# Expert-block buffers (list entries, gathered rows, weights, biases, transposed activations) moved from rotating pool tags to fixed tiles picked by block number

A Trainium2 kernel in Tile, reviewed for correctness before it was run.

## The reference

~~~python
import numpy as np
import jax
import jax.numpy as jnp
def _softmax(x, axis=-1):
    return jax.nn.softmax(x, axis=axis)
def _gelu(x):
    return jax.nn.gelu(x, approximate=True)
def _silu(x):
    return jax.nn.silu(x)
def _sigmoid(x):
    return jax.nn.sigmoid(x)
def _layernorm(x, axis=-1, eps=1e-05):
    m = jnp.mean(x, axis=axis, keepdims=True)
    v = jnp.var(x, axis=axis, keepdims=True)
    return (x - m) / jnp.sqrt(v + eps)
def _scatter_add(tgt, idx, src, axis=0):
    return tgt.at[idx].add(src)
def _segment_sum(src, seg, n):
    return jax.ops.segment_sum(src, seg, n)
kernel_name = 'mk_adaln_d1_jaxref_r4_f00bca'
def setup_inputs(seed: int=0):
    np.random.seed(seed)
    _w = jnp.asarray
    def _L0_attn_setup():
        import jax, jax.numpy as jnp
        import numpy as np
        EPS = 1e-08
        def _combine(c1, c2):
            a1, b1 = c1
            a2, b2 = c2
            return (a1 * a2, a2 * b1 + b2)
        key = jax.random.key(seed)
        ks = jax.random.split(key, 5)
        B, S, D = (4, 512, 256)
        H = 2 * D
        x = jax.random.normal(ks[0], (B, S, D), dtype=jnp.float32)
        rms_scale = jnp.ones((D,), dtype=jnp.float32)
        split_scale = jax.random.uniform(ks[1], (D,), dtype=jnp.float32)
        W_K = jax.random.normal(ks[2], (D, H), dtype=jnp.float32) * D ** (-0.5)
        W_ugg = jax.random.normal(ks[3], (D, 3 * H), dtype=jnp.float32) * D ** (-0.5)
        W_out = jax.random.normal(ks[4], (H, D), dtype=jnp.float32) * H ** (-0.5)
        return {'x': x, 'rms_scale': rms_scale, 'split_scale': split_scale, 'W_K': W_K, 'W_ugg': W_ugg, 'W_out': W_out}
    _L0_attn_in = _L0_attn_setup()
    def _L0_ffn_setup():
        import jax, jax.numpy as jnp
        import numpy as np
        N_EMBED = 256
        FFN_HIDDEN = 1024
        NUM_EXPERTS = 8
        TOP_K = 2
        key = jax.random.key(seed)
        ks = jax.random.split(key, 8)
        d, f, E = (N_EMBED, FFN_HIDDEN, NUM_EXPERTS)
        s_d = 1.0 / np.sqrt(d)
        s_f = 1.0 / np.sqrt(f)
        return {'x': jax.random.normal(ks[0], (2, 512, d), dtype=jnp.float32), 'Wg': jax.random.uniform(ks[1], (d, E), jnp.float32, -s_d, s_d), 'bg': jax.random.uniform(ks[2], (E,), jnp.float32, -s_d, s_d), 'W1': jax.random.uniform(ks[3], (E, d, f), jnp.float32, -s_d, s_d), 'b1': jax.random.uniform(ks[4], (E, f), jnp.float32, -s_d, s_d), 'W2': jax.random.uniform(ks[5], (E, f, d), jnp.float32, -s_f, s_f), 'b2': jax.random.uniform(ks[6], (E, d), jnp.float32, -s_f, s_f)}
    _L0_ffn_in = _L0_ffn_setup()
    _L0_c = _w((lambda *s: np.random.randn(*s).astype(np.float32) * 0.05)(4, 256))
    _L0_wmod = _w((lambda *s: np.random.randn(*s).astype(np.float32) * 0.05)(256, 6 * 256) * 256 ** (-0.5))
    _d = {'L0_attn_x': _L0_attn_in['x'], 'L0_attn_rms_scale': _L0_attn_in['rms_scale'], 'L0_attn_split_scale': _L0_attn_in['split_scale'], 'L0_attn_W_K': _L0_attn_in['W_K'], 'L0_attn_W_ugg': _L0_attn_in['W_ugg'], 'L0_attn_W_out': _L0_attn_in['W_out'], 'L0_ffn_Wg': _L0_ffn_in['Wg'], 'L0_ffn_bg': _L0_ffn_in['bg'], 'L0_ffn_W1': _L0_ffn_in['W1'], 'L0_ffn_b1': _L0_ffn_in['b1'], 'L0_ffn_W2': _L0_ffn_in['W2'], 'L0_ffn_b2': _L0_ffn_in['b2'], 'L0_c': _L0_c, 'L0_wmod': _L0_wmod}
    _x0 = _d['L0_attn_x']
    _d['L0_attn_x'] = jax.random.normal(jax.random.fold_in(jax.random.key(seed), 1), (4, 1024, 256), dtype=_x0.dtype)
    del _x0
    return _d
def reference(L0_attn_x, L0_attn_rms_scale, L0_attn_split_scale, L0_attn_W_K, L0_attn_W_ugg, L0_attn_W_out, L0_ffn_Wg, L0_ffn_bg, L0_ffn_W1, L0_ffn_b1, L0_ffn_W2, L0_ffn_b2, L0_c, L0_wmod):
    def _L0_attn_ref(x, rms_scale, split_scale, W_K, W_ugg, W_out):
        import jax, jax.numpy as jnp
        import numpy as np
        EPS = 1e-08
        def _combine(c1, c2):
            a1, b1 = c1
            a2, b2 = c2
            return (a1 * a2, a2 * b1 + b2)
        B, S, D = x.shape
        residual = x
        norm = jnp.linalg.norm(x, axis=-1, keepdims=True) * D ** (-0.5)
        xn = rms_scale * x / (norm + EPS) * split_scale
        K = jax.nn.sigmoid(xn @ W_K)
        u, g_in, g_out = jnp.split(xn @ W_ugg, 3, axis=-1)
        u = u * jax.nn.sigmoid(g_in) * (1.0 - K)
        g_out = jax.nn.sigmoid(g_out)
        Kshift = jnp.concatenate([jnp.zeros_like(K[:, :1]), K[:, :-1]], axis=1)
        _, outputs = jax.lax.associative_scan(_combine, (Kshift, u), axis=1)
        y = outputs * g_out @ W_out
        return y + residual
    def _L0_ffn_ref(x, Wg, bg, W1, b1, W2, b2):
        import jax, jax.numpy as jnp
        import numpy as np
        N_EMBED = 256
        FFN_HIDDEN = 1024
        NUM_EXPERTS = 8
        TOP_K = 2
        gate_scores = jax.nn.softmax(x @ Wg + bg, axis=-1)
        topk_scores, topk_idx = jax.lax.top_k(gate_scores, TOP_K)
        topk_scores = topk_scores / (jnp.sum(topk_scores, axis=-1, keepdims=True) + 1e-08)
        onehot = jax.nn.one_hot(topk_idx, NUM_EXPERTS, dtype=x.dtype)
        combine_w = jnp.einsum('bsk,bske->bse', topk_scores, onehot)
        output = jnp.zeros_like(x)
        for e in range(NUM_EXPERTS):
            h = jax.nn.gelu(x @ W1[e] + b1[e])
            y = h @ W2[e] + b2[e]
            output = output + y * combine_w[..., e:e + 1]
        return output
    x = L0_attn_x
    mod = (_silu(L0_c) @ L0_wmod).reshape(L0_c.shape[0], 6, 1, -1)
    sa, ca, ga, sb, cb, gb = (mod[:, 0], mod[:, 1], mod[:, 2], mod[:, 3], mod[:, 4], mod[:, 5])
    ga = (2 * (ga >= 0) - 1) * jnp.maximum(jnp.abs(ga), 0.25)
    gb = (2 * (gb >= 0) - 1) * jnp.maximum(jnp.abs(gb), 0.25)
    h = _layernorm(x, axis=-1) * (1 + ca) + sa
    x = x + ga * _L0_attn_ref(h, L0_attn_rms_scale, L0_attn_split_scale, L0_attn_W_K, L0_attn_W_ugg, L0_attn_W_out)
    h = _layernorm(x, axis=-1) * (1 + cb) + sb
    x = x + gb * _L0_ffn_ref(h, L0_ffn_Wg, L0_ffn_bg, L0_ffn_W1, L0_ffn_b1, L0_ffn_W2, L0_ffn_b2)
    return x
_drawn_inputs = setup_inputs
def setup_inputs(seed=0):
    import zlib
    import numpy as np
    out = dict(_drawn_inputs(seed))
    spreads = {'L0_attn_rms_scale': (1.0, 0.6)}
    factors = {'L0_attn_split_scale': 4.433,
     'L0_attn_W_K': 8.0,
     'L0_ffn_bg': 8.0,
     'L0_ffn_b1': 25.42,
     'L0_ffn_b2': 8.0}
    for name, (base, spread) in spreads.items():
        noise = np.random.default_rng([zlib.crc32(name.encode()), seed]).standard_normal(out[name].shape)
        drawn = base * np.exp(spread * noise) if base else spread * noise
        out[name] = jnp.asarray(drawn.astype(out[name].dtype))
    for name, factor in factors.items():
        out[name] = (out[name] * factor).astype(out[name].dtype)
    return out
~~~

## The kernel before

This version deadlocked:

~~~text
DeadlockException: Deadlock detected!
Tile w1_34_5564 (needed by I-5568, InstDMACopy from kernel.py::662) is waiting for a slot of tag 'w1' of pool 'weights' (bufs=2); all of that tag's slots are held by w1_32_5384, w1_33_5474.
If the tiles on a line above must be live at the same time, raise bufs= for their tag or give some of them another tag.
  line 903, in kernel: with _tile.TileContext(nc) as tc:
~~~

~~~python
from contextlib import ExitStack
import concourse.bass as bass
import concourse.tile as tile
from concourse import mybir
from concourse.bass import IndirectOffsetOnAxis, ds, ts
from concourse.masks import make_identity
from concourse._compat import with_exitstack
F32 = mybir.dt.float32
I32 = mybir.dt.int32
AF = mybir.ActivationFunctionType
ALU = mybir.AluOpType
AX = mybir.AxisListType
PSUM = bass.MemoryType.PSUM
SP = mybir.EngineType.SP
@with_exitstack
def tile_adaln_block(
    ctx: ExitStack,
    tc: tile.TileContext,
    x: bass.AP,
    rms_scale: bass.AP,
    split_scale: bass.AP,
    W_K: bass.AP,
    W_ugg: bass.AP,
    W_out: bass.AP,
    Wg: bass.AP,
    bg: bass.AP,
    W1: bass.AP,
    b1: bass.AP,
    W2: bass.AP,
    b2: bass.AP,
    c: bass.AP,
    wmod: bass.AP,
    out: bass.AP,
):
    nc = tc.nc
    P = 128
    B, S, D = x.shape
    H = W_out.shape[0]
    E, _, F = W1.shape
    T = B * S
    KC = D // P
    HC = H // P
    FC = F // P
    NT = S // P
    TB = 512
    NB = S // TB
    NCH = T // TB
    TPB = TB // P
    TK = 256
    HK = TK // P
    LN_EPS = 1e-5
    RMS_EPS = 1e-8
    TOPK_EPS = 1e-8
    FAR = float(1 << 20)
    NJ = (2 * T + E * (TK - 1)) // TK
    BPE = T // TK
    NE = 8
    EARLY_B = 2
    assert NE <= (2 * EARLY_B * S - E * (TK - 1)) // TK
    dram = ctx.enter_context(tc.tile_pool(name="dram", bufs=1, space=bass.MemoryType.DRAM))
    hx = dram.tile([T, 2 * D], F32, tag="hx", name="hx")
    n_places = E * T + TK
    lists = dram.tile([n_places, 2], I32, tag="lists", name="lists")
    rows = dram.tile([B, 6, D], F32, tag="rows", name="rows")
    b1d = dram.tile([E, P, FC], F32, tag="b1d", name="b1d")
    out_rows = out.rearrange("b s d -> (b s) d")
    const = ctx.enter_context(tc.tile_pool(name="const", bufs=1))
    apool = ctx.enter_context(tc.tile_pool(name="attn", bufs=1))
    deep = ctx.enter_context(tc.tile_pool(name="deep", bufs=2))
    work = ctx.enter_context(tc.tile_pool(name="work", bufs=3))
    small = ctx.enter_context(tc.tile_pool(name="small", bufs=2))
    xpool = ctx.enter_context(tc.tile_pool(name="blocks", bufs=2))
    ps_tr = ctx.enter_context(tc.tile_pool(name="ps_tr", bufs=2, space=PSUM))
    ps_mm = ctx.enter_context(tc.tile_pool(name="ps_mm", bufs=4, space=PSUM))
    ps_y = ctx.enter_context(tc.tile_pool(name="ps_y", bufs=2, space=PSUM))
    order = ctx.enter_context(ExitStack())
    order.enter_context(
        tc.manual_schedule(
            engines={
                mybir.EngineType.PE, mybir.EngineType.DVE, mybir.EngineType.Pool,
                mybir.EngineType.Activation, mybir.EngineType.SP,
            }
        )
    )
    wk_sb = apool.tile([P, KC, H], F32, tag="wk", name="wk_sb")
    wu_sb = apool.tile([P, KC, 3 * H], F32, tag="wu", name="wu_sb")
    wo_sb = apool.tile([P, HC, D], F32, tag="wo", name="wo_sb")
    kts = [
        [apool.tile([P, TB + 1], F32, tag=f"kt{i}{hc}", name=f"kt{i}{hc}") for hc in range(HC)]
        for i in range(NB)
    ]
    ends = [apool.tile([P, TB], F32, tag=f"s{hc}", name=f"s{hc}") for hc in range(HC)]
    X = {}
    def load_x(c_: int, eng):
        xb = deep.tile([P, TPB, D], F32, tag="x", name=f"x_{c_}", bufs=5)
        b, i = divmod(c_, NB)
        src = x[b].rearrange("(n p) d -> p n d", p=P)
        eng.dma_start(out=xb, in_=src[:, ts(i, TPB), :])
        X[c_] = {"x": xb}
    setup_ctx = ctx.enter_context(ExitStack())
    setup = setup_ctx.enter_context(tc.tile_pool(name="setup", bufs=1))
    c_sb = setup.tile([B, D], F32, tag="c", name="c_sb")
    wmod_sb = setup.tile([P, KC, 6 * D], F32, tag="wmod", name="wmod_sb")
    b1_sb = setup.tile([E * FC, P], F32, tag="b1", name="b1_sb")
    rms_sb = setup.tile([P, KC], F32, tag="rms", name="rms_sb")
    split_sb = setup.tile([P, KC], F32, tag="split", name="split_sb")
    rs_sb = const.tile([P, KC], F32, tag="rs", name="rs_sb")
    wg_sb = const.tile([P, KC, E], F32, tag="wg", name="wg_sb")
    bg_sb = const.tile([P, E], F32, tag="bg", name="bg_sb")
    wmod_r = wmod.rearrange("(k p) m -> p k m", p=P)
    wu_r = W_ugg.rearrange("(k p) h -> p k h", p=P)
    nc.sync.dma_start(out=c_sb, in_=c)
    load_x(0, nc.scalar)
    nc.sync.dma_start(out=wmod_sb[:, :, : 2 * D], in_=wmod_r[:, :, : 2 * D])
    nc.sync.dma_start(out=wmod_sb[:, :, 2 * D :], in_=wmod_r[:, :, 2 * D :])
    nc.sync.dma_start(out=wk_sb, in_=W_K.rearrange("(k p) h -> p k h", p=P))
    for g in (1, 0, 2):
        nc.sync.dma_start(out=wu_sb[:, :, ts(g, H)], in_=wu_r[:, :, ts(g, H)])
    load_x(1, nc.sync)
    nc.sync.dma_start(out=wo_sb, in_=W_out.rearrange("(c p) d -> p c d", p=P))
    load_x(2, nc.sync)
    ident = const.tile([P, P], F32, tag="ident", name="ident")
    make_identity(nc, ident)
    ones = const.tile([P, P], F32, tag="ones", name="ones")
    nc.gpsimd.memset(ones, 1.0)
    before = const.tile([P, P], F32, tag="before", name="before")
    nc.gpsimd.affine_select(
        before, ones, [[1, P]], ALU.is_gt, 0.0, base=0, channel_multiplier=-1
    )
    rank_of = const.tile([P, NT, E], F32, tag="rank_of", name="rank_of")
    head = const.tile([P, E], F32, tag="head", name="head")
    for e in range(E):
        nc.gpsimd.memset(rank_of[:, :, e : e + 1], float(E - e))
        nc.gpsimd.memset(head[:, e : e + 1], float(e * T))
    again = const.tile([P, E, NT], F32, tag="again", name="again")
    nc.gpsimd.memset(again, 1.0)
    nc.gpsimd.memset(again[:, :, 0:1], 0.0)
    count = const.tile([P, E], F32, tag="count", name="count")
    nc.gpsimd.memset(count, 0.0)
    token = const.tile([P, NT], F32, tag="token", name="token")
    nc.gpsimd.iota(
        token, [[P, NT]], base=0, channel_multiplier=1, allow_small_or_imprecise_dtypes=True
    )
    number = const.tile([P, NJ], F32, tag="number", name="number")
    nc.gpsimd.iota(
        number, [[1, NJ]], base=0, channel_multiplier=0, allow_small_or_imprecise_dtypes=True
    )
    for hc in range(HC):
        nc.gpsimd.memset(kts[0][hc][:, 0:1], 0.0)
    n_pre = n_places // P
    pre = setup.tile([P, n_pre, 2], I32, tag="pre", name="pre")
    nc.gpsimd.memset(pre, 0)
    nc.gpsimd.iota(pre[:, :, 0], [[1, n_pre]], base=0, channel_multiplier=n_pre % P)
    expo = const.tile([P, 2, TPB], F32, tag="expo", name="expo")
    nc.gpsimd.memset(expo[:, 0, :], -0.5)
    nc.gpsimd.memset(expo[:, 1, :], 0.5)
    def clamp_gate(g, what: str):
        shape = [g.shape[0], D]
        size = setup.tile(shape, F32, tag="size", name=f"size{what}")
        sign = setup.tile(shape, F32, tag="sign", name=f"sign{what}")
        nc.vector.tensor_scalar(size, g, -1.0, 0.25, ALU.mult, ALU.max)
        nc.vector.tensor_max(size, size, g)
        nc.vector.tensor_scalar(sign, g, 0.0, 2.0, ALU.is_ge, ALU.mult)
        nc.vector.scalar_tensor_tensor(g, sign, -1.0, size, ALU.add, ALU.mult)
    def stats(xb, what: str):
        st = small.tile([P, TPB, 6], F32, tag="st", name=f"st_{what}")
        mv = small.tile([P, TPB, 2], F32, tag="mv", name=f"mv_{what}", bufs=4)
        rstd = small.tile([P, TPB], F32, tag="rstd", name=f"rstd_{what}", bufs=4)
        for n in range(TPB):
            nc.vector.bn_stats(st[:, n, :], xb[:, n, :])
        for n in range(TPB):
            nc.vector.bn_aggr(mv[:, n, :], st[:, n, :])
        nc.vector.tensor_scalar_add(rstd, mv[:, :, 1], LN_EPS)
        nc.gpsimd.tensor_tensor(rstd, rstd, expo[:, 0, :], ALU.pow)
        return mv, rstd
    def modulated(dst, xb, st, scale, shift, n):
        mv, rstd = st
        nc.vector.scalar_tensor_tensor(
            dst[:, n, :], xb[:, n, :], mv[:, n, 0:1], scale, ALU.subtract, ALU.mult
        )
        nc.vector.scalar_tensor_tensor(
            dst[:, n, :], dst[:, n, :], rstd[:, n : n + 1], shift, ALU.mult, ALU.add
        )
    sc = setup.tile([B, D], F32, tag="sc", name="sc")
    nc.scalar.activation(sc, c_sb, AF.Sigmoid)
    nc.vector.tensor_mul(sc, sc, c_sb)
    scT = setup.tile([P, KC, B], F32, tag="scT", name="scT")
    pt = ps_tr.tile([P, TB], F32, tag="tr", name="pt_c")
    for k in range(KC):
        nc.tensor.transpose(pt[:, k * B : (k + 1) * B], sc[:, ts(k, P)], ident[:B, :B])
    nc.vector.tensor_copy(scT.rearrange("p k b -> p (k b)"), pt[:, : KC * B])
    scB = setup.tile([P, KC, P], F32, tag="scB", name="scB")
    nc.vector.tensor_copy(scB, scT[:, :, 0:1].broadcast_to((P, KC, P)))
    mda = deep.tile([P, 2, D], F32, tag="mda", name="mda_0")
    mdf = deep.tile([P, 3, D], F32, tag="mdf", name="mdf_0")
    X[0]["stats"] = stats(X[0]["x"], "a0")
    def first_rows(i: int):
        w = min(TB, 5 * D - i * TB)
        pm = ps_mm.tile([P, TB], F32, tag="mm", name=f"pm0_{i}")
        for k in range(KC):
            nc.tensor.matmul(
                pm[:, :w],
                lhsT=scB[:, k, :],
                rhs=wmod_sb[:, k, ds(i * TB, w)],
                start=(k == 0),
                stop=(k == KC - 1),
            )
        return pm
    pm = first_rows(0)
    nc.vector.tensor_scalar_add(mda[:, 1, :], pm[:, D:], 1.0)
    nc.scalar.copy(mda[:, 0, :], pm[:, :D])
    pm = first_rows(1)
    nc.scalar.copy(mdf[:, 0:2, :].rearrange("p r d -> p (r d)"), pm)
    pm = first_rows(2)
    nc.scalar.activation(mdf[:, 2, :], pm[:, :D], AF.Identity, bias=ones[:, 0:1])
    rows_sb = setup.tile([B, 6, D], F32, tag="rows_sb", name="rows_sb")
    for i in range(6 * D // TB):
        pm = ps_mm.tile([P, TB], F32, tag="mm", name=f"pm_{i}")
        for k in range(KC):
            nc.tensor.matmul(
                pm[:B, :],
                lhsT=scT[:, k, :],
                rhs=wmod_sb[:, k, ts(i, TB)],
                start=(k == 0),
                stop=(k == KC - 1),
            )
        nc.scalar.copy(rows_sb[:, 2 * i : 2 * i + 2, :].rearrange("b r d -> b (r d)"), pm[:B, :])
    with nc.allow_non_contiguous_dma(reason="a few hundred elements, once"):
        nc.scalar.dma_start(out=rms_sb, in_=rms_scale.rearrange("(k p) -> p k", p=P))
        nc.scalar.dma_start(out=split_sb, in_=split_scale.rearrange("(k p) -> p k", p=P))
    def other_loads():
        nc.scalar.dma_start(out=b1_sb, in_=b1.rearrange("e (c p) -> (e c) p", p=P))
        nc.scalar.dma_start(out=wg_sb, in_=Wg.rearrange("(k p) e -> p k e", p=P))
        nc.scalar.dma_start(out=bg_sb, in_=bg.rearrange("(o e) -> o e", o=1).broadcast_to((P, E)))
    def other_rows():
        for j in (1, 4):
            nc.vector.tensor_scalar_add(rows_sb[:, j, :], rows_sb[:, j, :], 1.0)
        for j in (2, 5):
            clamp_gate(rows_sb[:, j, :], f"r{j}")
        nc.sync.dma_start(out=rows, in_=rows_sb)
        nc.vector.tensor_single_scalar(pre[:, :, 0], pre[:, :, 0], P - 1, ALU.bitwise_and)
        b1T = setup.tile([P, E, FC], F32, tag="b1T", name="b1T")
        pb = ps_tr.tile([P, TB], F32, tag="tr", name="pt_b1")
        nc.tensor.transpose(pb[:, : E * FC], b1_sb, ident[: E * FC, : E * FC])
        nc.vector.tensor_copy(b1T.rearrange("p e c -> p (e c)"), pb[:, : E * FC])
        nc.scalar.dma_start(out=lists.rearrange("(p r) c -> p r c", p=P), in_=pre)
        with nc.allow_non_contiguous_dma(reason="rows of 32 bytes, once"):
            nc.scalar.dma_start(out=b1d.rearrange("e p c -> p e c"), in_=b1T)
    MDA, MDF = {0: mda}, {0: mdf}
    def load_mda(b: int):
        if b < B:
            MDA[b] = deep.tile([P, 2, D], F32, tag="mda", name=f"mda_{b}")
            nc.sync.dma_start(out=MDA[b], in_=rows[b : b + 1, :2, :].broadcast_to((P, 2, D)))
    def load_mdf(b: int):
        if b < B:
            MDF[b] = deep.tile([P, 3, D], F32, tag="mdf", name=f"mdf_{b}")
            nc.sync.dma_start(out=MDF[b], in_=rows[b : b + 1, 2:5, :].broadcast_to((P, 3, D)))
    hx_stores, hx_gates, x1_stores = [], [], []
    def store_gb(b: int):
        hx_gates.append(
            nc.scalar.dma_start(
                out=hx[ts(b, S), D:], in_=rows[b, 5:6, :].broadcast_to((S, D))
            )
        )
    def wide_row(row):
        return row.unsqueeze(1).broadcast_to((P, TPB, D))
    WO = {}
    def scale_out(b: int):
        WO[b] = deep.tile([P, HC, D], F32, tag="wob", name=f"wo_{b}", bufs=1)
        nc.vector.tensor_mul(
            WO[b], wo_sb, MDF[b][:, 0, :].unsqueeze(1).broadcast_to((P, HC, D))
        )
    def a_stats(c_):
        X[c_]["stats"] = stats(X[c_]["x"], f"a{c_}")
    def a_mod(c_):
        h = deep.tile([P, TPB, D], F32, tag="h", name=f"h_{c_}")
        u = work.tile([P, TPB, D], F32, tag="u", name=f"u_{c_}", bufs=1)
        X[c_].update(h=h, u=u)
        md = MDA[c_ // NB]
        for n in range(TPB):
            modulated(h, X[c_]["x"], X[c_]["stats"], md[:, 1, :], md[:, 0, :], n)
    def a_square(c_):
        h, u = X[c_]["h"], X[c_]["u"]
        ss = small.tile([P, TPB], F32, tag="ss", name=f"ss_{c_}")
        X[c_]["ss"] = ss
        for n in range(TPB):
            nc.scalar.activation(
                u[:, n, :], h[:, n, :], AF.Square, accum_out=ss[:, n : n + 1]
            )
    def a_root(c_):
        ss = X[c_]["ss"]
        nc.vector.tensor_scalar(ss, ss, 1.0 / D, 1e-30, ALU.mult, ALU.max)
        nc.gpsimd.tensor_tensor(ss, ss, expo[:, 1, :], ALU.pow)
    def a_scale(c_):
        h, ss, u = X[c_]["h"], X[c_]["ss"], X[c_]["u"]
        nc.vector.tensor_scalar_add(ss, ss, RMS_EPS)
        nc.vector.reciprocal(ss, ss)
        for n in range(TPB):
            nc.vector.tensor_scalar_mul(u[:, n, :], h[:, n, :], ss[:, n : n + 1])
    def a_skip(c_):
        h, xb = X[c_]["h"], X[c_]["x"]
        nc.gpsimd.tensor_mul(h, h, wide_row(MDF[c_ // NB][:, 0, :]))
        nc.gpsimd.tensor_add(xb, xb, h)
    def transposes(src, dst, what, scales):
        for k in range(KC):
            pt = ps_tr.tile([P, TB], F32, tag="tr", name=f"pt{what}_{k}")
            for t in range(TPB):
                nc.tensor.transpose(pt[:, ts(t, P)], src[:, t, ts(k, P)], ident)
            if scales:
                nc.scalar.activation(dst[:, k, :], pt, AF.Copy, scale=rs_sb[:, k : k + 1])
            else:
                nc.scalar.copy(dst[:, k, :], pt)
    def a_turn(c_):
        hT = deep.tile([P, KC, TB], F32, tag="hT", name=f"hT_{c_}")
        X[c_]["hT"] = hT
        transposes(X[c_]["u"], hT, f"a{c_}", True)
    def project(c_, hc, mid=()):
        hT = X[c_]["hT"]
        part = c_ % NB
        X[c_].setdefault("z", [])
        z = work.tile([P, TB], F32, tag="z", name=f"z_{c_}_{hc}", bufs=6)
        X[c_]["z"].append(z)
        kt = kts[part][hc]
        nu = work.tile([P, TB], F32, tag="nu", name=f"nu_{c_}_{hc}", bufs=2)
        go = work.tile([P, TB], F32, tag="go", name=f"go_{c_}_{hc}", bufs=2)
        def product(w, col, what):
            ps = ps_mm.tile([P, TB], F32, tag="mm", name=f"p{what}_{c_}_{hc}")
            for k in range(KC):
                nc.tensor.matmul(
                    ps,
                    lhsT=w[:, k, col : col + P],
                    rhs=hT[:, k, :],
                    start=(k == 0),
                    stop=(k == KC - 1),
                )
            return ps
        ps = product(wk_sb, hc * P, "k")
        nc.scalar.activation(kt[:, 1:], ps, AF.Sigmoid)
        if part < NB - 1:
            nc.scalar.activation(kts[part + 1][hc][:, 0:1], ps[:, TB - 1 :], AF.Sigmoid)
        nc.scalar.activation(nu, product(wu_sb, H + hc * P, "gi"), AF.Sigmoid)
        for step in mid:
            step()
        nc.vector.tensor_mul(nu, nu, product(wu_sb, hc * P, "u"))
        nc.scalar.activation(go, product(wu_sb, 2 * H + hc * P, "go"), AF.Sigmoid)
        nc.vector.scalar_tensor_tensor(nu, kt[:, 1:], 1.0, nu, ALU.subtract, ALU.mult)
        if part < NB - 1:
            s_ = ends[hc]
        else:
            s_ = work.tile([P, TB], F32, tag="s", name=f"s_{c_}_{hc}", bufs=2)
        first = 0.0 if part == 0 else ends[hc][:, TB - 1 :]
        nc.vector.tensor_tensor_scan(s_, kt[:, :TB], nu, first, ALU.mult, ALU.subtract)
        nc.vector.tensor_mul(z, s_, go)
    def o_pe(c_):
        z, wo = X[c_]["z"], WO[c_ // NB]
        X[c_]["py"] = []
        for q in range(TPB // 2):
            py = ps_y.tile([P, 2, D], F32, tag="y", name=f"pya_{c_}_{q}")
            X[c_]["py"].append(py)
            for t in range(2):
                for hc in range(HC):
                    nc.tensor.matmul(
                        py[:, t, :],
                        lhsT=z[hc][:, ts(2 * q + t, P)],
                        rhs=wo[:, hc, :],
                        start=(hc == 0),
                        stop=(hc == HC - 1),
                    )
    def o_resid(c_):
        xb = X[c_]["x"]
        b, i = divmod(c_, NB)
        for q in range(TPB // 2):
            at = ds(2 * q, 2)
            nc.vector.tensor_add(xb[:, at, :], xb[:, at, :], X[c_]["py"][q])
        x1_stores.append(
            nc.sync.dma_start(
                out=out[b].rearrange("(n p) d -> p n d", p=P)[:, ts(i, TPB), :], in_=xb
            )
        )
    def f_stats(c_):
        X[c_]["stats"] = stats(X[c_]["x"], f"f{c_}")
    def f_shift(c_):
        mv, rstd = X[c_]["stats"]
        nmr = small.tile([P, TPB], F32, tag="nmr", name=f"nmr_{c_}")
        X[c_]["nmr"] = nmr
        nc.vector.scalar_tensor_tensor(nmr, mv[:, :, 0], -1.0, rstd, ALU.mult, ALU.mult)
    def f_norm(c_):
        h, xb, nmr, (_, rstd) = new_h2(c_), X[c_]["x"], X[c_]["nmr"], X[c_]["stats"]
        for n in range(TPB):
            nc.scalar.activation(
                h[:, n, :], xb[:, n, :], AF.Identity,
                bias=nmr[:, n : n + 1], scale=rstd[:, n : n + 1],
            )
    def new_h2(c_):
        X[c_]["h2"] = deep.tile([P, TPB, D], F32, tag="h2", name=f"h2_{c_}")
        return X[c_]["h2"]
    def f_mod(c_):
        h, md = X[c_]["h2"], MDF[c_ // NB]
        nc.vector.tensor_mul(h, h, wide_row(md[:, 2, :]))
        nc.gpsimd.tensor_add(h, h, wide_row(md[:, 1, :]))
    def f_mod_alone(c_):
        h, md = new_h2(c_), MDF[c_ // NB]
        for n in range(TPB):
            modulated(h, X[c_]["x"], X[c_]["stats"], md[:, 2, :], md[:, 1, :], n)
    def f_store(c_):
        b, i = divmod(c_, NB)
        hx_stores.append(
            nc.sync.dma_start(
                out=hx[ts(b, S), :D].rearrange("(n p) d -> p n d", p=P)[:, ts(i, TPB), :],
                in_=X[c_]["h2"],
            )
        )
    def f_turn(c_):
        hT = deep.tile([P, KC, TB], F32, tag="hT2", name=f"hT2_{c_}", bufs=1)
        X[c_]["hT2"] = hT
        transposes(X[c_]["h2"], hT, f"f{c_}", False)
    sh = [P, NT, E]
    def wide(v):
        return v.unsqueeze(2).broadcast_to((P, NT, E))
    def over(v):
        return v.unsqueeze(1).broadcast_to((P, NT, E))
    R = {}
    def f_gate(c_):
        b, i = divmod(c_, NB)
        if i == 0:
            R[b] = {"p": small.tile(sh, F32, tag="p", name=f"p_{b}")}
        hT = X[c_]["hT2"]
        pl = ps_tr.tile([P, TPB, E], F32, tag="tr", name=f"pl_{c_}")
        for n in range(TPB):
            for k in range(KC):
                nc.tensor.matmul(
                    pl[:, n, :],
                    lhsT=hT[:, k, ts(n, P)],
                    rhs=wg_sb[:, k, :],
                    start=(k == 0),
                    stop=(k == KC - 1),
                )
        nc.vector.tensor_add(
            R[b]["p"][:, ts(i, TPB), :], pl, bg_sb.unsqueeze(1).broadcast_to((P, TPB, E))
        )
    scattered = {"out": [], "in": []}
    waiting = []
    between = const.tile([P, 1], F32, tag="between", name="between")
    def scatter(place, what, kind):
        waiting.append((place, what, kind))
    def drain(n: int):
        for _ in range(min(n, len(waiting))):
            nc.gpsimd.memset(between, 0.0)
            scatter_now(*waiting.pop(0))
    def scatter_now(place, what, kind):
        ins = nc.gpsimd.indirect_dma_start(
            out=lists[:, :],
            out_offset=IndirectOffsetOnAxis(ap=place, axis=0),
            in_=what,
            in_offset=None,
            bounds_check=E * T - 1,
            oob_is_err=False,
        )
        for other in scattered[kind]:
            tc.declare_no_dep(ins.ins, other.ins, reason="other places")
        if kind == "in" and not scattered[kind]:
            wait_for(ins, scattered["out"])
        scattered[kind].append(ins)
    def r_softmax(b):
        p = R[b]["p"]
        m = small.tile([P, NT], F32, tag="m", name=f"m_{b}")
        nc.vector.tensor_reduce(m, p, AX.X, ALU.max)
        nc.vector.tensor_sub(p, p, wide(m))
    def r_exp(b):
        nc.scalar.activation(R[b]["p"], R[b]["p"], AF.Exp)
    def r_pick(b):
        p = R[b]["p"]
        m = small.tile([P, NT], F32, tag="m", name=f"m2_{b}")
        nc.vector.tensor_reduce(m, p, AX.X, ALU.add)
        nc.vector.reciprocal(m, m)
        nc.vector.tensor_mul(p, p, wide(m))
        pick = [small.tile(sh, F32, tag=f"pick{r}", name=f"pick{r}_{b}") for r in range(2)]
        best = [small.tile([P, NT], F32, tag=f"best{r}", name=f"best{r}_{b}") for r in range(2)]
        rest = small.tile(sh, F32, tag="rest", name=f"rest_{b}")
        key = small.tile(sh, F32, tag="key", name=f"key_{b}")
        top = small.tile([P, NT], F32, tag="top", name=f"top_{b}")
        for r in range(2):
            src = p if r == 0 else rest
            nc.vector.tensor_reduce(best[r], src, AX.X, ALU.max)
            nc.vector.tensor_tensor(key, src, wide(best[r]), ALU.is_equal)
            nc.vector.tensor_mul(key, key, rank_of)
            nc.vector.tensor_reduce(top, key, AX.X, ALU.max)
            nc.vector.tensor_tensor(pick[r], key, wide(top), ALU.is_equal)
            if r == 0:
                nc.vector.scalar_tensor_tensor(rest, pick[0], -2.0, p, ALU.mult, ALU.add)
        R[b].update(pick=pick, best=best, key=key)
        chose = small.tile(sh, F32, tag="chose", name=f"chose_{b}")
        nc.vector.tensor_add(chose, pick[0], pick[1])
        upto = small.tile([P, E, NT], F32, tag="upto", name=f"upto_{b}")
        by_e = small.tile([P, E, NT], F32, tag="by_e", name=f"by_e_{b}")
        nc.vector.tensor_copy(by_e, chose.rearrange("p n e -> p e n"))
        nc.vector.tensor_tensor_scan(
            upto.rearrange("p e n -> p (e n)"),
            again.rearrange("p e n -> p (e n)"),
            by_e.rearrange("p e n -> p (e n)"),
            0.0,
            ALU.mult,
            ALU.add,
        )
        earlier = small.tile(sh, F32, tag="earlier", name=f"earlier_{b}")
        nc.vector.tensor_sub(earlier, upto.rearrange("p e n -> p n e"), chose)
        ended = small.tile([P, E], F32, tag="ended", name=f"ended_{b}")
        nc.vector.tensor_copy(ended, upto[:, :, NT - 1])
        R[b].update(chose=chose, earlier=earlier, ended=ended)
        total = small.tile([P, NT], F32, tag="total", name=f"total_{b}")
        nc.vector.tensor_add(total, best[0], best[1])
        nc.vector.tensor_scalar_add(total, total, TOPK_EPS)
        nc.vector.reciprocal(total, total)
        pay = [small.tile([P, NT, 2], I32, tag=f"pay{r}", name=f"pay{r}_{b}") for r in range(2)]
        for r in range(2):
            nc.vector.tensor_scalar_add(pay[r][:, :, 0], token, float(b * S))
            nc.vector.tensor_mul(pay[r][:, :, 1].bitcast(F32), best[r], total)
        R[b]["pay"] = pay
    def r_rank_pe(b):
        chose = R[b]["chose"]
        pr = ps_tr.tile([P, NT + 1, E], F32, tag="tr", name=f"pr_{b}")
        flat = pr[:, :NT, :].rearrange("p n e -> p (n e)")
        nc.tensor.matmul(
            flat, lhsT=before, rhs=chose.rearrange("p n e -> p (n e)"), start=True, stop=False
        )
        nc.tensor.matmul(
            flat, lhsT=ones, rhs=R[b]["earlier"].rearrange("p n e -> p (n e)"),
            start=False, stop=True,
        )
        nc.tensor.matmul(pr[:, NT, :], lhsT=ones, rhs=R[b]["ended"], start=True, stop=True)
        R[b]["pr"] = pr
    def r_place(b):
        pick, pay, key, pr = (R[b][n] for n in ("pick", "pay", "key", "pr"))
        rank = small.tile(sh, F32, tag="rank", name=f"rank_{b}")
        nc.vector.tensor_add(rank, pr[:, :NT, :], over(count))
        nc.vector.tensor_add(count, count, pr[:, NT, :])
        if b == 0:
            nm = 2
            shn = [P, nm, E]
            gap = small.tile(shn, F32, tag="gap", name="gap", bufs=1)
            at = small.tile(shn, F32, tag="at", name="at", bufs=1)
            no = small.tile(shn, F32, tag="no", name="no", bufs=1)
            ati = small.tile(shn, I32, tag="ati", name="ati", bufs=1)
            payn = small.tile([P, nm, 2], I32, tag="payn", name="payn", bufs=1)
            nc.gpsimd.memset(payn, 0)
            nc.vector.tensor_copy(payn[:, :, 0], token[:, :nm])
            nc.vector.tensor_sub(
                gap, token[:, :nm].unsqueeze(2).broadcast_to(tuple(shn)), rank[:, :nm, :]
            )
            nc.vector.scalar_tensor_tensor(
                at, gap, -1.0, head.unsqueeze(1).broadcast_to(tuple(shn)), ALU.mult, ALU.add
            )
            nc.vector.tensor_scalar(no, gap, float(P), FAR, ALU.is_ge, ALU.mult)
            nc.vector.tensor_add(at, at, no)
            nc.vector.scalar_tensor_tensor(
                at, R[b]["chose"][:, :nm, :], FAR, at, ALU.mult, ALU.add
            )
            nc.vector.tensor_scalar_add(ati, at, float(P - 1))
            for n in range(nm):
                for e in range(E):
                    scatter(ati[:, n, e : e + 1], payn[:, n, :], "out")
        nc.vector.tensor_add(rank, rank, over(head))
        for r in range(2):
            place = small.tile([P, NT], F32, tag=f"place{r}", name=f"place{r}_{b}")
            placei = small.tile([P, NT], I32, tag=f"placei{r}", name=f"placei{r}_{b}")
            nc.vector.tensor_mul(key, pick[r], rank)
            nc.vector.tensor_reduce(place, key, AX.X, ALU.add)
            nc.vector.tensor_copy(placei, place)
            for n in range(NT):
                scatter(placei[:, n : n + 1], pay[r][:, n, :], "in")
    def blocks_of(shift: float):
        what = f"{int(shift)}"
        nbi = small.tile([P, E], I32, tag=f"nbi{what}", name=f"nbi{what}", bufs=1)
        nb = small.tile([P, E], F32, tag=f"nb{what}", name=f"nb{what}", bufs=1)
        nc.vector.tensor_scalar_add(nbi, count, shift)
        nc.vector.tensor_single_scalar(nbi, nbi, TK.bit_length() - 1, ALU.arith_shift_right)
        nc.vector.tensor_copy(nb, nbi)
        return nb
    def up_to(nb, what):
        cum = small.tile([P, E], F32, tag=f"cum{what}", name=f"cum{what}", bufs=1)
        nc.vector.tensor_tensor_scan(cum, ones[:, :E], nb, 0.0, ALU.mult, ALU.add)
        return cum
    def table(cum, step, lead, n, what):
        tab = small.tile([P, 2, n], I32, tag=f"tab{what}", name=f"tab{what}", bufs=1)
        past = small.tile([P, n, E], F32, tag="past", name=f"past{what}", bufs=1)
        who = small.tile([P, n], F32, tag="who", name=f"who{what}", bufs=1)
        at = small.tile([P, n], F32, tag="atb", name=f"atb{what}", bufs=1)
        shape = (P, n, E)
        nc.vector.tensor_tensor(
            past,
            number[:, :n].unsqueeze(2).broadcast_to(shape),
            cum.unsqueeze(1).broadcast_to(shape),
            ALU.is_ge,
        )
        nc.vector.tensor_reduce(who, past, AX.X, ALU.add)
        nc.vector.tensor_mul(past, past, step.unsqueeze(1).broadcast_to(shape))
        nc.vector.tensor_reduce(at, past, AX.X, ALU.add)
        nc.vector.tensor_scalar_min(tab[:, 0, :], who, float(E - 1))
        nc.vector.tensor_sub(at, number[:, :n], at)
        if lead is not None:
            nc.vector.tensor_scalar(at, at, lead, None, ALU.add)
        nc.vector.scalar_tensor_tensor(at, who, float(BPE), at, ALU.mult, ALU.add)
        nc.vector.tensor_scalar_min(tab[:, 1, :], at, float(E * BPE))
        return tab
    done = const.tile([P, E + 1], F32, tag="done", name="done")
    nc.gpsimd.memset(done, 0.0)
    def early_table():
        nb = blocks_of(0.0)
        cum = up_to(nb, "e")
        tab = table(cum, nb, None, NE, "e")
        left = small.tile([P, E], F32, tag="left", name="left", bufs=1)
        nc.vector.tensor_sub(left, nb, cum)
        nc.vector.tensor_scalar(left, left, float(NE), 0.0, ALU.add, ALU.max)
        nc.vector.tensor_tensor(done[:, :E], left, nb, ALU.min)
        return tab
    def late_table():
        nb = blocks_of(float(TK - 1))
        nc.vector.tensor_sub(nb, nb, done[:, :E])
        cum = up_to(nb, "l")
        step = small.tile([P, E], F32, tag="step", name="step", bufs=1)
        nc.vector.tensor_sub(step, done[:, :E], done[:, 1:])
        nc.vector.tensor_add(step, step, nb)
        total = small.tile([P, 1], I32, tag="totalb", name="totalb", bufs=1)
        nc.vector.tensor_scalar_add(total, cum[:, E - 1 :], float(NE))
        return table(cum, step, done[:, 0:1], NJ - NE, "l"), total
    by_block = lists.rearrange("(j h p) c -> j p h c", p=P, h=HK)
    W1r = W1.rearrange("e (k p) f -> e p k f", p=P)
    W2r = W2.rearrange("e (c p) d -> e p c d", p=P)
    why = "both are clamped on the chip"
    BK = {}
    pools = {}
    def seen(j: int):
        return EARLY_B * S if j < NE else T
    def fetch(j: int, tab, i: int):
        wpool = pools["w"]
        e = nc.values_load(
            tab[0:1, 0, i : i + 1], engines=[SP], min_val=0, max_val=E - 1,
            skip_runtime_bounds_check_because=why,
        )
        at = nc.values_load(
            tab[0:1, 1, i : i + 1], engines=[SP], min_val=0, max_val=E * BPE,
            skip_runtime_bounds_check_because=why,
        )
        ent = xpool.tile([P, HK, 2], I32, tag="ent", name=f"ent_{j}", bufs=4)
        with nc.allow_non_contiguous_dma(reason="pairs of a list"):
            ld = nc.sync.dma_start(out=ent, in_=by_block[at])
        hb, gathers = [], []
        for t in range(HK):
            g = xpool.tile([P, 2 * D], F32, tag=f"hb{t}", name=f"hb_{j}_{t}", bufs=3)
            gathers.append(
                nc.gpsimd.indirect_dma_start(
                    out=g, out_offset=None, in_=hx[: seen(j), :],
                    in_offset=IndirectOffsetOnAxis(ap=ent[:, t, 0:1], axis=0),
                    bounds_check=seen(j) - 1, oob_is_err=False,
                )
            )
            hb.append(g)
        w1 = wpool.tile([P, KC, F], F32, tag="w1", name=f"w1_{j}")
        w2 = wpool.tile([P, FC, D], F32, tag="w2", name=f"w2_{j}")
        bb = wpool.tile([P, FC], F32, tag="bb", name=f"bb_{j}")
        b2b = wpool.tile([P, D], F32, tag="b2b", name=f"b2b_{j}")
        nc.sync.dma_start(out=w1, in_=W1r[e])
        nc.sync.dma_start(out=bb, in_=b1d[e])
        nc.sync.dma_start(out=w2, in_=W2r[e])
        nc.sync.dma_start(out=b2b, in_=b2[ds(e, 1), :].broadcast_to((P, D)))
        BK[j] = dict(ent=ent, hb=hb, w1=w1, w2=w2, bb=bb, b2b=b2b, ld=ld, gathers=gathers, acc=[])
    def wait_for(ins, others):
        for other in others:
            tc.add_manual_dep(
                ins.ins, other.ins.name,
                mybir.DependencyInfo(mybir.DependencyClass.Sync, mybir.DependencyReason.DATA),
                reason="all of it is there",
            )
    def b_turn(j: int):
        hb = BK[j]["hb"]
        pt = ps_tr.tile([P, KC, TK], F32, tag="tr", name=f"ptx_{j}")
        for k in range(KC):
            for t in range(HK):
                nc.tensor.transpose(pt[:, k, ts(t, P)], hb[t][:, ts(k, P)], ident)
        xT = xpool.tile([P, KC, TK], F32, tag="xT", name=f"xT_{j}")
        nc.vector.tensor_copy(xT, pt)
        BK[j]["xT"] = xT
    def b_up(j: int):
        w1, bb, xT = (BK[j][n] for n in ("w1", "bb", "xT"))
        g = xpool.tile([P, FC, TK], F32, tag="g", name=f"g_{j}", bufs=1)
        BK[j]["g"] = g
        for f2 in range(FC // 2):
            ph = ps_mm.tile([P, 2, TK], F32, tag="mm", name=f"ph_{j}_{f2}")
            for u in range(2):
                fc = 2 * f2 + u
                for k in range(KC):
                    nc.tensor.matmul(
                        ph[:, u, :],
                        lhsT=w1[:, k, ts(fc, P)],
                        rhs=xT[:, k, :],
                        start=(k == 0),
                        stop=(k == KC - 1),
                    )
            for u in range(2):
                fc = 2 * f2 + u
                nc.scalar.activation(
                    g[:, fc, :], ph[:, u, :], AF.Gelu_apprx_tanh, bias=bb[:, fc : fc + 1]
                )
    def b_down(j: int):
        g, w2, b2b, ent, hb = (BK[j][n] for n in ("g", "w2", "b2b", "ent", "hb"))
        for t in range(HK):
            py = ps_y.tile([P, D], F32, tag="y", name=f"pye_{j}_{t}")
            for fc in range(FC):
                nc.tensor.matmul(
                    py,
                    lhsT=g[:, fc, ts(t, P)],
                    rhs=w2[:, fc, :],
                    start=(fc == 0),
                    stop=(fc == FC - 1),
                )
            yb = xpool.tile([P, D], F32, tag="yb", name=f"yb_{j}_{t}", bufs=4)
            nc.vector.tensor_add(yb, py, b2b)
            nc.vector.scalar_tensor_tensor(
                yb, yb, ent[:, t, 1:2].bitcast(F32), hb[t][:, D:], ALU.mult, ALU.mult
            )
            BK[j]["acc"].append(
                nc.gpsimd.indirect_dma_start(
                    out=out_rows[: seen(j)],
                    out_offset=IndirectOffsetOnAxis(ap=ent[:, t, 0:1], axis=0),
                    in_=yb, in_offset=None, bounds_check=seen(j) - 1, oob_is_err=True,
                    compute_op=ALU.add,
                )
            )
    a_mod(0)
    a_square(0)
    a_root(0)
    a_stats(1)
    nc.vector.tensor_mul(rs_sb, rms_sb, split_sb)
    a_scale(0)
    a_turn(0)
    clamp_gate(mdf[:, 0, :], "0")
    tab = {}
    for c_ in range(NCH):
        nxt, prv, old = c_ + 1, c_ - 1, c_ - 2
        more, was, been = nxt < NCH, prv >= 0, old >= 0
        b, part = divmod(c_, NB)
        route = old // NB if been and old % NB == NB - 1 else None
        placed = (c_ - 3) // NB if c_ >= 3 and (c_ - 3) % NB == NB - 1 else None
        if c_ + 3 < NCH:
            load_x(c_ + 3, nc.sync)
        if more:
            a_mod(nxt)
        if placed is not None:
            r_place(placed)
        project(c_, 0, [lambda: a_square(nxt)] if more else [])
        drain(4)
        a_skip(c_)
        if was:
            o_pe(prv)
            o_resid(prv)
        if been:
            f_turn(old)
        if part == NB - 1:
            load_mdf(b + 1)
        if c_ == 0:
            other_loads()
            other_rows()
        if part == 0:
            scale_out(b)
        if more:
            a_root(nxt)
        if was:
            f_stats(prv)
        if placed == EARLY_B - 1:
            tab["e"] = early_table()
        project(c_, 1)
        drain(4)
        if been:
            f_gate(old)
        if part == 0:
            if c_ == 0:
                setup_ctx.close()
                pools["w"] = ctx.enter_context(tc.tile_pool(name="weights", bufs=2))
            load_mda(b + 1)
            if c_ == 0:
                load_mdf(1)
        if more:
            a_scale(nxt)
        else:
            fetch(0, tab["e"], 0)
            wait_for(BK[0]["ld"], scattered["out"] + scattered["in"])
            fetch(1, tab["e"], 1)
        if was:
            f_shift(prv)
        if route is not None:
            r_softmax(route)
        project(
            c_, 2,
            ([lambda: f_norm(prv)] if was else [])
            + ([lambda: r_exp(route)] if route is not None else []),
        )
        drain(4)
        if more:
            a_turn(nxt)
        else:
            b_turn(0)
        if part == 0:
            store_gb(b)
        if c_ + 2 < NCH:
            a_stats(c_ + 2)
        if was:
            f_mod(prv)
            f_store(prv)
        if route is not None:
            r_pick(route)
        project(c_, 3)
        drain(4)
        if route is not None:
            r_rank_pe(route)
    last = NCH - 1
    fetch(2, tab["e"], 2)
    f_turn(last - 1)
    r_place(B - 2)
    b_up(0)
    b_turn(1)
    o_pe(last)
    f_gate(last - 1)
    o_resid(last)
    f_stats(last)
    drain(4)
    b_down(0)
    fetch(3, tab["e"], 3)
    f_mod_alone(last)
    f_store(last)
    drain(6)
    b_up(1)
    f_turn(last)
    b_turn(2)
    b_down(1)
    fetch(4, tab["e"], 4)
    drain(6)
    f_gate(last)
    r_softmax(B - 1)
    b_up(2)
    r_exp(B - 1)
    b_turn(3)
    r_pick(B - 1)
    r_rank_pe(B - 1)
    b_down(2)
    fetch(5, tab["e"], 5)
    r_place(B - 1)
    def later(j: int):
        if j < NE:
            fetch(j, tab["e"], j)
        elif j < NJ:
            fetch(j, tab["l"], j - NE)
    def block(j: int):
        b_up(j)
        if j + 1 < NJ:
            b_turn(j + 1)
        if waiting:
            drain(8)
        b_down(j)
        later(j + 3)
    sure = 2 * T // TK
    for j in range(3, sure):
        if j == 3:
            tab["l"], total = late_table()
        block(j)
        if j == NE:
            for ins in BK[j]["acc"]:
                wait_for(ins, x1_stores)
        if j + 3 == NE:
            wait_for(BK[NE]["ld"], scattered["in"])
            for ins in BK[NE]["gathers"]:
                wait_for(ins, hx_stores + hx_gates)
    n_blocks = nc.values_load(
        total[0:1, 0:1], min_val=sure, max_val=NJ, skip_runtime_bounds_check_because=why
    )
    def rest(j: int):
        with tc.If(n_blocks > j):
            block(j)
            if j + 1 < NJ:
                rest(j + 1)
    rest(sure)
    order.close()
_INS = [
    "L0_attn_x", "L0_attn_rms_scale", "L0_attn_split_scale", "L0_attn_W_K", "L0_attn_W_ugg",
    "L0_attn_W_out", "L0_ffn_Wg", "L0_ffn_bg", "L0_ffn_W1", "L0_ffn_b1", "L0_ffn_W2", "L0_ffn_b2",
    "L0_c", "L0_wmod",
]
_OUTS = [((4, 1024, 256), "float32")]
def kernel(**inputs):
    import numpy as _np
    import concourse.bacc as _bacc
    import concourse.tile as _tile
    from concourse import mybir as _mybir
    from concourse.bass_utils import run_bass_kernel_spmd as _run
    nc = _bacc.Bacc("TRN2", target_bir_lowering=False, num_devices=1)
    arrays, args = {}, []
    for name in _INS:
        a = _np.ascontiguousarray(inputs[name])
        arrays[f"in_{name}_dram"] = a
        args.append(nc.dram_tensor(f"in_{name}_dram", a.shape, _mybir.dt.from_np(a.dtype), kind="ExternalInput").ap())
    for i, (shape, dtype) in enumerate(_OUTS):
        dt = _mybir.dt.from_np(_np.dtype(dtype))
        args.append(nc.dram_tensor(f"out_{i}_dram", shape, dt, kind="ExternalOutput").ap())
    with _tile.TileContext(nc) as tc:
        tile_adaln_block(tc, *args)
    r = _run(nc, [arrays], core_ids=[0])
    got = tuple(r.results[0][f"out_{i}_dram"] for i in range(len(_OUTS)))
    return got[0]
~~~

## The change

The expert phase prefetches each 256-row block up to three blocks ahead, and its last blocks run inside nested `tc.If` bodies. There, a rotating weight tag waited for a slot whose holder's readers lay inside a later conditional. The new helper `turns` allocates each buffer once as a `bufs=1` tile per slot and returns slot `j % n` for block `j`. No allocation then has to wait for a slot across an `If`, while the buffer counts (4 entries, 3 gathers, 2 weight sets, 2 transposes) and the SBUF footprint stay the same.

~~~diff
--- before.py
+++ after.py
@@ -628,8 +628,14 @@
     W2r = W2.rearrange("e (c p) d -> e p c d", p=P)
     why = "both are clamped on the chip"
     BK = {}
     pools = {}
+    kept = {}
+    def turns(pool, n: int, shape, dtype, tag: str, j: int):
+        slots = kept.setdefault(tag, [None] * n)
+        if slots[j % n] is None:
+            slots[j % n] = pool.tile(shape, dtype, tag=f"{tag}{j % n}", name=f"{tag}_{j % n}", bufs=1)
+        return slots[j % n]
     def seen(j: int):
         return EARLY_B * S if j < NE else T
     def fetch(j: int, tab, i: int):
         wpool = pools["w"]
@@ -640,26 +646,26 @@
         at = nc.values_load(
             tab[0:1, 1, i : i + 1], engines=[SP], min_val=0, max_val=E * BPE,
             skip_runtime_bounds_check_because=why,
         )
-        ent = xpool.tile([P, HK, 2], I32, tag="ent", name=f"ent_{j}", bufs=4)
+        ent = turns(xpool, 4, [P, HK, 2], I32, "ent", j)
         with nc.allow_non_contiguous_dma(reason="pairs of a list"):
             ld = nc.sync.dma_start(out=ent, in_=by_block[at])
         hb, gathers = [], []
         for t in range(HK):
-            g = xpool.tile([P, 2 * D], F32, tag=f"hb{t}", name=f"hb_{j}_{t}", bufs=3)
+            g = turns(xpool, 3, [P, 2 * D], F32, f"hb{t}", j)
             gathers.append(
                 nc.gpsimd.indirect_dma_start(
                     out=g, out_offset=None, in_=hx[: seen(j), :],
                     in_offset=IndirectOffsetOnAxis(ap=ent[:, t, 0:1], axis=0),
                     bounds_check=seen(j) - 1, oob_is_err=False,
                 )
             )
             hb.append(g)
-        w1 = wpool.tile([P, KC, F], F32, tag="w1", name=f"w1_{j}")
-        w2 = wpool.tile([P, FC, D], F32, tag="w2", name=f"w2_{j}")
-        bb = wpool.tile([P, FC], F32, tag="bb", name=f"bb_{j}")
-        b2b = wpool.tile([P, D], F32, tag="b2b", name=f"b2b_{j}")
+        w1 = turns(wpool, 2, [P, KC, F], F32, "w1", j)
+        w2 = turns(wpool, 2, [P, FC, D], F32, "w2", j)
+        bb = turns(wpool, 2, [P, FC], F32, "bb", j)
+        b2b = turns(wpool, 2, [P, D], F32, "b2b", j)
         nc.sync.dma_start(out=w1, in_=W1r[e])
         nc.sync.dma_start(out=bb, in_=b1d[e])
         nc.sync.dma_start(out=w2, in_=W2r[e])
         nc.sync.dma_start(out=b2b, in_=b2[ds(e, 1), :].broadcast_to((P, D)))
@@ -676,9 +682,9 @@
         pt = ps_tr.tile([P, KC, TK], F32, tag="tr", name=f"ptx_{j}")
         for k in range(KC):
             for t in range(HK):
                 nc.tensor.transpose(pt[:, k, ts(t, P)], hb[t][:, ts(k, P)], ident)
-        xT = xpool.tile([P, KC, TK], F32, tag="xT", name=f"xT_{j}")
+        xT = turns(xpool, 2, [P, KC, TK], F32, "xT", j)
         nc.vector.tensor_copy(xT, pt)
         BK[j]["xT"] = xT
     def b_up(j: int):
         w1, bb, xT = (BK[j][n] for n in ("w1", "bb", "xT"))
~~~

## The check

The check is the build for the chip, then a run in the instruction-level simulator with its race detector on. The run must end, and the outputs must be finite and agree with the reference within bounds. The ways it can end:

A. it passes
B. a data race: two accesses to the same memory (SBUF, PSUM or DRAM) that nothing orders, a PSUM bank conflict among them
C. a semaphore race: a wait that different increments can meet, or an increment or clear that is not ordered with a wait and can change what the wait sees
D. deadlock or hang: instructions wait on each other for ever, whether the build finds the cycle, the simulator stops, or the run times out
E. NaN or inf turns up in an output or on the way
F. wrong values: finite, but they differ from the reference by more than the check allows
G. a read of memory that was never written or still holds another tile's data, or an access out of bounds
H. the build refuses the kernel: no space, an operand or instruction that the hardware rules do not allow, or a check of the builder such as low-precision accumulation
I. the chip stops the program with an error

## The review, before the run

**Build and slots.** T = 4096 and TK = 256 give `sure` = 32 and NJ = 39. The old build stopped at `fetch(34)`, emitted in `block(31)` before `tc.If(n_blocks > 32)`. It needed the slot of `w1_32`, whose readers are inside that `If`. After the change each tag (`w10`, `w11`, `ent0`..`ent3`, `hb00`..) holds one tile, so nothing waits for a slot. Tags do not collide and the bytes match the old total. The expert-block tiles that still rotate (`g`, `yb`, `ptx`, `ph`, `pye`) are written and consumed within one call or one block. That closes the known cycle.

**What the old slots also did.** Separate tiles `w1_0` and `w1_2` told Tile which data a reader wanted. The DMA for `w1_2` was held until `b_up(0)` had released `w1_0`, even though `b_up(0)` is written later. With one shared tile, only program order gives meaning: a read sees the last write emitted before it. Each buffer therefore needs its write for `j + n` emitted after the last read for `j`.

- `ent`, n = 4: `fetch(j+3)` follows `b_down(j)`, and j+1, j+2, j+3 sit in other slots. Safe.
- `hb`, n = 3: `fetch(j+3)` reuses the slot of j, after `b_turn(j)` and the `hb[t][:, D:]` read in `b_down(j)`. The prologue keeps this: `fetch(3)` follows `b_down(0)`, `fetch(4)` follows `b_down(1)`, and `fetch(5)` follows `b_down(2)`. Safe.
- `xT`, n = 2: `b_turn(j+1)` follows `b_up(j)`, so the write for j+2 comes after `b_up(j+1)`. Safe.
- `w1`, `w2`, `bb`, `b2b`, n = 2: three fetches are outstanding over two slots. This does not hold.

**The weights, worked out.** `fetch(0)` and `fetch(1)` are emitted in the last loop trip. `fetch(2, tab["e"], 2)` comes next, and only later `b_up(0)`. Since 2 % 2 = 0, `fetch(2)` overwrites `w1_0`, `w2_0`, `bb_0` and `b2b_0` before any instruction of block 0 has read them. Tile orders the second DMA after the first, then orders `b_up(0)` after the second.

In steady state `block(j)` ends with `later(j + 3)`, which writes slot (j+1) % 2. `b_up(j+1)`, in the following block, then reads that slot. Every block j, up to those with no fetch of j+2, computes with the weights and biases of block j+2. Its gathered rows, combine weights and scatter indices are still those of block j.

**Does it show?** It is harmless only where blocks j and j+2 belong to the same expert. The eight early blocks take entries only from the first 2048 tokens, about two blocks for each expert they reach, so most of them change expert within two steps. Blocks 6 and 7 take the weights of blocks 8 and 9, where the late table starts again at the first expert with blocks left. The late part changes expert up to seven times, about two blocks wrong at each change. Roughly half the blocks apply a wrong expert.

The gate `gb` is clamped to at least 0.25 in magnitude, and `b1` and `b2` are scaled up. Errors should be around 0.1 on outputs of order 1, over many rows, too large for rounding tolerance.

**Races.** Repeated DMAs into one tile and the matmuls reading it are ordered by Tile's access tracking. The order is well defined but the content is wrong, so no race report is expected.

**Uninitialised reads and NaN.** Every slot is written before it is read, and all values are real weights, so results stay finite. Phantom blocks are clamped to list block 128, which exists because `n_places` is 129 × 256.

**Hang.** All new dependencies point backwards in program order and the engines follow that order, so no cycle forms. Some doubt remains over tiles whose last reader is in a nested `If`.

**Scatters.** The list drains and the manual waits are unchanged. The 16 entries of the last batch drain in blocks 3 and 4, before `fetch(8)`.

**Least trust:** `w1 = turns(wpool, 2, ...)` and its three siblings, against `fetch(2)` before `b_up(0)` and `later(j + 3)`.

Chances: A 4%, B 4%, C 1%, D 8%, E 1%, F 78%, G 2%, H 2%, I 0%.

Forecast: F.

## The result

The version gave wrong values.

~~~text
output 0 (4, 1024, 256): relative error 6.988e-02 (under 2e-2 is asked for); farthest at (3, 1006, 175): -0.4816399812698364 for 0.12350422143936157
~~~

## The repair

A later version passed the same check. Against the failing version:

~~~diff
--- before.py
+++ after.py
@@ -627,7 +627,7 @@
     W1r = W1.rearrange("e (k p) f -> e p k f", p=P)
     W2r = W2.rearrange("e (c p) d -> e p c d", p=P)
     why = "both are clamped on the chip"
-    BK = {}
+    BK, tab = {}, {}
     pools = {}
     kept = {}
     def turns(pool, n: int, shape, dtype, tag: str, j: int):
@@ -637,16 +637,16 @@
         return slots[j % n]
     def seen(j: int):
         return EARLY_B * S if j < NE else T
-    def fetch(j: int, tab, i: int):
-        wpool = pools["w"]
-        e = nc.values_load(
-            tab[0:1, 0, i : i + 1], engines=[SP], min_val=0, max_val=E - 1,
+    def entry(j: int, row: int, most: int):
+        what, i = (tab["e"], j) if j < NE else (tab["l"], j - NE)
+        return nc.values_load(
+            what[0:1, row, i : i + 1], engines=[SP], min_val=0, max_val=most,
             skip_runtime_bounds_check_because=why,
         )
-        at = nc.values_load(
-            tab[0:1, 1, i : i + 1], engines=[SP], min_val=0, max_val=E * BPE,
-            skip_runtime_bounds_check_because=why,
-        )
+    def fetch_rows(j: int):
+        if j >= NJ:
+            return
+        at = entry(j, 1, E * BPE)
         ent = turns(xpool, 4, [P, HK, 2], I32, "ent", j)
         with nc.allow_non_contiguous_dma(reason="pairs of a list"):
             ld = nc.sync.dma_start(out=ent, in_=by_block[at])
@@ -661,6 +661,12 @@
                 )
             )
             hb.append(g)
+        BK[j] = dict(ent=ent, hb=hb, ld=ld, gathers=gathers, acc=[])
+    def fetch_weights(j: int):
+        if j >= NJ:
+            return
+        wpool = pools["w"]
+        e = entry(j, 0, E - 1)
         w1 = turns(wpool, 2, [P, KC, F], F32, "w1", j)
         w2 = turns(wpool, 2, [P, FC, D], F32, "w2", j)
         bb = turns(wpool, 2, [P, FC], F32, "bb", j)
@@ -669,7 +675,10 @@
         nc.sync.dma_start(out=bb, in_=b1d[e])
         nc.sync.dma_start(out=w2, in_=W2r[e])
         nc.sync.dma_start(out=b2b, in_=b2[ds(e, 1), :].broadcast_to((P, D)))
-        BK[j] = dict(ent=ent, hb=hb, w1=w1, w2=w2, bb=bb, b2b=b2b, ld=ld, gathers=gathers, acc=[])
+        BK[j].update(w1=w1, w2=w2, bb=bb, b2b=b2b)
+    def fetch(j: int):
+        fetch_rows(j + 3)
+        fetch_weights(j + 2)
     def wait_for(ins, others):
         for other in others:
             tc.add_manual_dep(
@@ -740,7 +749,6 @@
     a_scale(0)
     a_turn(0)
     clamp_gate(mdf[:, 0, :], "0")
-    tab = {}
     for c_ in range(NCH):
         nxt, prv, old = c_ + 1, c_ - 1, c_ - 2
         more, was, been = nxt < NCH, prv >= 0, old >= 0
@@ -788,9 +796,11 @@
         if more:
             a_scale(nxt)
         else:
-            fetch(0, tab["e"], 0)
+            fetch_rows(0)
+            fetch_weights(0)
             wait_for(BK[0]["ld"], scattered["out"] + scattered["in"])
-            fetch(1, tab["e"], 1)
+            fetch_rows(1)
+            fetch_weights(1)
         if was:
             f_shift(prv)
         if route is not None:
@@ -819,7 +829,7 @@
         if route is not None:
             r_rank_pe(route)
     last = NCH - 1
-    fetch(2, tab["e"], 2)
+    fetch_rows(2)
     f_turn(last - 1)
     r_place(B - 2)
     b_up(0)
@@ -830,7 +840,7 @@
     f_stats(last)
     drain(4)
     b_down(0)
-    fetch(3, tab["e"], 3)
+    fetch(0)
     f_mod_alone(last)
     f_store(last)
     drain(6)
@@ -838,7 +848,7 @@
     f_turn(last)
     b_turn(2)
     b_down(1)
-    fetch(4, tab["e"], 4)
+    fetch(1)
     drain(6)
     f_gate(last)
     r_softmax(B - 1)
@@ -848,13 +858,8 @@
     r_pick(B - 1)
     r_rank_pe(B - 1)
     b_down(2)
-    fetch(5, tab["e"], 5)
+    fetch(2)
     r_place(B - 1)
-    def later(j: int):
-        if j < NE:
-            fetch(j, tab["e"], j)
-        elif j < NJ:
-            fetch(j, tab["l"], j - NE)
     def block(j: int):
         b_up(j)
         if j + 1 < NJ:
@@ -862,7 +867,7 @@
         if waiting:
             drain(8)
         b_down(j)
-        later(j + 3)
+        fetch(j)
     sure = 2 * T // TK
     for j in range(3, sure):
         if j == 3:
~~~

## Which parts matter

Each of these was run through the same check:

- only the part of the repair at lines 630 to 630 (from `BK = {}`) of the failing version: gave wrong values, as before

## Why

**The fault.** The change gave `w1`, `w2`, `bb` and `b2b` two fixed tiles each, for example `w1 = turns(wpool, 2, [P, KC, F], F32, "w1", j)`, where `turns` returns `slots[j % n]`. The calls to `fetch` still ran three blocks ahead of use. With fixed tiles, a reader gets whatever the last write emitted before it put there.

**Prologue.** The code emits `fetch(0, ...)` and `fetch(1, ...)` in the last trip of the `c_` loop. It then emits `fetch(2, tab["e"], 2)`, and only later `b_up(0)`. Since 2 % 2 = 0, block 2's weights overwrite block 0's before any instruction has read them. `fetch(3, ...)` likewise overwrites slot 1 after `b_down(0)` and before `b_up(1)`.

**Steady state.** `block(j)` ends with `later(j + 3)`, which writes slot (j + 1) % 2, and the next read of that slot is `b_up(j + 1)`. So every block j that has a fetch for j + 2 (j ≤ 36, as NJ = 39) computes with the weights and biases of block j + 2. `ent` has four slots, `hb` three, and `xT` is written only one block ahead, so rows, combine weights and scatter indices stay right. The numbers are finite, but they are wrong wherever blocks j and j + 2 belong to different experts.

**The message.** The farthest element is (3, 1006, 175), token 3 × 1024 + 1006 = 4078. Early blocks cover only tokens below `EARLY_B * S` = 2048, so late blocks serve it. `r_place` ranks tokens in ascending order, so at most 17 entries follow it in each chosen expert's list. It therefore sits in that expert's last block, or in the one before it. There j + 2 lies past the expert's end. Where block j + 2 is fetched, the table gives a later expert, except for expert 7, where it is clamped, and a token's two experts cannot both be 7. The worst element lies where this fault predicts error.

**The earlier deadlock had the same root.** In code order, the DMA into `w1_34` stands in `block(31)`. The last reads of its holder `w1_32` stand later, inside `tc.If(n_blocks > j)` with j = 32. The waiter needed a slot freed only by that later code. Three fetches over two weight slots caused that wait, and fixed tiles turned it into an overwrite.

**The repair.** It splits `fetch` in two. `fetch(j)`, called after `b_down(j)`, now runs `fetch_rows(j + 3)` and `fetch_weights(j + 2)`. The weights for j + 2 go into slot j % 2 after block j's last read and before `b_up(j + 2)`. The prologue follows suit: `fetch_rows(2)` alone before `b_up(0)`, then `fetch(0)`, `fetch(1)` and `fetch(2)` after their `b_down`. This cures the fault, since each block again reads its own expert's weights.

`BK[j].update(...)`, `entry` and the `j >= NJ` returns serve the split. Moving `tab` to `BK, tab = {}, {}` does nothing for the values: that part alone gave wrong values as before, and removing the later `tab = {}` only belongs to the move.

**Not settled.** The other parts were not run singly. The share of blocks hit is not shown. Three weight slots with the old calls would also restore the order, at about 17 KiB more per partition; whether that fits is not run.

## On a chip

A chip would also give wrong values: the order of the weight DMAs and the matmuls is fixed by the emitted program, and waits that keep that order deliver the wrong expert's weights. This rests on the code alone; no chip run is shown.

## The review in hindsight

The review named the fault and the letter. The deciding step was a rule stated for every buffer, that the write for j + n must be emitted "after the last read for `j`", then tested buffer by buffer. It passed `ent`, `hb` and `xT` and failed the weights: "three fetches are outstanding over two slots".

It then placed `fetch(2, tab["e"], 2)` before `b_up(0)` with 2 % 2 = 0, and carried the same count into `later(j + 3)`. It also asked whether blocks j and j + 2 differ in expert, which turns a wrong buffer into a visible error.

The size estimate, "around 0.1 on outputs of order 1", and "Roughly half the blocks" were guesses. The run reports a relative error of 6.988e-02 and a worst element off by about 0.6, and does not give the share of blocks. The forecast leaned on the size estimate for an error "too large for rounding tolerance", and the reported error is indeed above the 2e-2 asked for.

## What to carry to other kernels

When rotating tiles become fixed tiles picked by `j % n`, the wait for a free slot disappears and emission order alone decides which data a reader sees. For each buffer, list the write for j + n and the last read for j in code order, prologue included. A prefetch distance larger than the slot count can show as a wait or deadlock with rotating tiles, and as silent use of the wrong data with fixed ones.
